# A change to a kernel

A Trainium2 kernel in raw Bass. Each change is traced through the code before it is run; then its result is given, and at the end why.

## The inputs

The reference program's inputs, by name, type and shape:

~~~text
x: float32 [50000, 128]
src: int32 [25000]
dst: int32 [25000]
edge_attr_128: float32 [25000, 128]
edge_type_1001: int32 [25000]
edge_weight: float32 [25000]
L0_gnn_W_self: float32 [2, 128, 128]
L0_gnn_b_self: float32 [2, 128]
L0_gnn_W_neigh: float32 [2, 128, 128]
L0_gnn_b_neigh: float32 [2, 128]
L0_gnn_layer_bias: float32 [2, 128]
L0_gnn_W_agg: float32 [128, 128]
L0_gnn_b_agg: float32 [128]
L1_gnn_W_lin: float32 [128, 128]
L1_gnn_b_lin: float32 [128]
L1_gnn_W_msg: float32 [128, 128]
L1_gnn_b_msg: float32 [128]
L1_gnn_W_upd: float32 [256, 128]
L1_gnn_b_upd: float32 [128]
L2_gnn_W1: float32 [256, 256]
L2_gnn_b1: float32 [256]
L2_gnn_ln_g: float32 [256]
L2_gnn_ln_b: float32 [256]
L2_gnn_W2: float32 [256, 128]
L2_gnn_b2: float32 [128]
L3_gnn_rel_emb: float32 [1001, 128]
L3_gnn_W1: float32 [128, 128]
L3_gnn_W2: float32 [128, 128]
L3_gnn_ln1_g: float32 [128]
L3_gnn_ln1_b: float32 [128]
L3_gnn_ln2_g: float32 [128]
L3_gnn_ln2_b: float32 [128]
~~~

## The kernel

This version passes the check below. Parts that the changes do not touch are left out, as marked.

~~~python
from contextlib import ExitStack
import concourse.bass as bass
from concourse import mybir
F32 = mybir.dt.float32
F16 = mybir.dt.float16
BF16 = mybir.dt.bfloat16
I32 = mybir.dt.int32
U16 = mybir.dt.uint16
ALU = mybir.AluOpType
ACT = mybir.ActivationFunctionType
AX_X = mybir.AxisListType.X
PE_ENGINE = mybir.EngineType.PE
ACT_ENGINE = mybir.EngineType.Activation
POOL_ENGINE = mybir.EngineType.Pool
P = 128
D = 128
N = 50000
E = 25000
NREL = 1001
HID = 256
K = 4
ROWS = K * P
GROUPS = -(-N // ROWS)
LAST_NODES = (N - (GROUPS - 1) * ROWS) // K
XROWS = GROUPS * ROWS
TILES = -(-E // P)
FULL_PARTS = E // TILES
REST = E - FULL_PARTS * TILES
BATCHES = TILES // K
STEPS = GROUPS + TILES - 1
FOURS = -(-STEPS // K)
CHUNKS = 7
PARTS_AT = (0, 13, 25, 37, BATCHES)
# ... lines 34 to 44 stand in the diff
RECORD = {"dst": FIELDS + D, "src": FIELDS}
SRC, DST, WEIGHT, TYPE, EDGE, DKEY, SKEY = range(7)
SLOPE = 0.2
EPS = 1e-5
BOTH = 4
SETTLE = None
IN_RANGE = "the table is built on the chip from counts of tiles and groups, which bound it"
def pipeline(engine, n, unroll, stages):
    ahead = min(item[1] for item in stages if item)
    stages = [item and (item[0], item[1] - ahead) for item in stages]
    lag_max = max(item[1] for item in stages if item)
    def step(j, u):
        for item in stages:
            if item is SETTLE:
                engine.drain()
                continue
# ... lines 61 to 69 left out
    def held(i, q, slot):
        if not isinstance(i, int) or i < n:
            stage(i, q, slot)
# ... lines 73 to 75 left out
def program(nc, t, out):
    ctx = ExitStack()
    with ctx:
        def sb(name, shape, dt=F32):
            return ctx.enter_context(nc.sbuf_tensor(name, shape, dt))
# ... lines 81 to 86 left out
        rec_d = {n: dram(f"records_by_{n}", (P * TILES, width), I32) for n, width in RECORD.items()}
# ... lines 88 to 91 left out
        rel_edge_d = dram("rel_of_edges", (P, TILES, D))
# ... lines 93 to 119 left out
        bmsg_k = sb("bmsg_k", [3 * K + 3, ROWS], BF16)
        b_hid = sb("b_hid", [P, HID])
        b_out = sb("b_out", [P, D])
        g3 = sb("g3", [P, 2, D])
        b3 = sb("b3", [P, 2, D])
        stat = sb("stat", [P, 3, K, 6])
        mv = sb("mv", [P, 3, 4, K, 2])
        shift = sb("shift", [P, 3, 4, K])
        rstd = sb("rstd", [P, 3, 4, K])
        vare = sb("vare", [P, 3, 4, K])
        negmean = sb("negmean", [P, 3, 4, K])
        neg_half = sb("neg_half", [P, K])
        pos_half = sb("pos_half", [P, 11])
        record = sb("record", [P, TILES, FIELDS], I32)
        place = {"src": sb("place_src", [P, TILES], I32)}
        sorted_by = {"dst": sb("sorted_by_dst", [P, TILES, FIELDS], I32)}
# ... lines 136 to 141 stand in the diff
        group_at = {"src": sb("group_at_src", [P, STEPS + 3])}
        pick0 = {"src": sb("pick0_src", [P, STEPS])}
        pick1 = {"src": sb("pick1_src", [TILES - P, STEPS])}
        early = -(-nc.sbuf_base // 64) * 64
        sorted_by["src"] = sb("sorted_by_src", [P, TILES, FIELDS], I32)
        keys_s = sb("keys_s", [P, TILES])
        keys_t0 = sb("keys_t0", [P, P])
        keys_t1 = sb("keys_t1", [TILES - P, P])
        base = -(-nc.sbuf_base // 64) * 64
        class Arena:
            def __init__(self, at):
                self.at = at
            def __call__(self, name, shape, dt=F32):
                size = {F32: 4, I32: 4, F16: 2, BF16: 2, U16: 2}[dt]
                for n in shape[1:]:
                    size *= n
# ... lines 158 to 160 left out
        front = Arena(base)
        total_row = {n: front(f"total_row_{n}", [1, GROUPS]) for n in ("dst", "src")}
        total_col = {n: front(f"total_col_{n}", [GROUPS, 1]) for n in ("dst", "src")}
        end_row_i = front("end_row_i", [1, GROUPS], I32)
        end_row_f = front("end_row_f", [1, GROUPS])
        end_col_i = front("end_col_i", [GROUPS, 1], I32)
# ... lines 167 to 170 left out
        tab_i = front("tab_i", [1, 4, STEPS + 3], I32)
        place["dst"] = front("place_dst", [P, TILES], I32)
        group_at["dst"] = front("group_at_dst", [P, STEPS + 3])
        pick0["dst"] = front("pick0_dst", [P, STEPS])
        pick1["dst"] = front("pick1_dst", [TILES - P, STEPS])
# ... lines 176 to 184 left out
        front.at = turned
        linked = front("linked_row", [GROUPS, ROWS], BF16)
        front.at = turned
# ... lines 188 to 197 left out
        src_i = front("src_i", [P, TILES], I32)
        dst_i = front("dst_i", [P, TILES], I32)
        type_i = front("type_i", [P, TILES], I32)
        weight = front("weight", [P, TILES])
        key_i = front("key_i", [P, TILES], I32)
        part_i = front("part_i", [P, TILES], I32)
        bin_f = front("bin_f", [P, TILES])
        low_f = {n: front(f"low_{n}", [P, TILES]) for n in ("dst", "src")}
        member = front("member", [P, MEMBERS, GROUPS], BF16)
        pause = front("pause", [P, 100])
        row = front("row", [P, ROW_RING, K, FIELDS + D], I32)
        counts_at = front.at
        in_eight = front("in_eight", [P, 8, GROUPS])
        counted_to, front.at = front.at, counts_at
        count = front("count", [GROUPS, ROWS])
        front.at = counted_to
        ahead = front("ahead", [P, 8, GROUPS])
        in_all = front("in_all", [P, GROUPS])
        total = front("total", [GROUPS, P])
        spot = front("spot", [P, TILES])
        spot_i = front("spot_i", [P, 28], I32)
        spot_p = front("spot_p", [P, 28], I32)
        spot_t = front("spot_t", [P, 28], I32)
        found = front("found", [P, 2, K, GROUPS])
# ... lines 222 to 234 stand in the diff
                self.hit_at, self.evac_at, self.end = at, held.at - (1 + pair) * evacs * ROWS * 4, held.at
# ... lines 236 to 246 stand in the diff
        sums = node("sums", [P, 8, ROWS])
        overlaid = node.at
        inv3 = node("inv3", [3, 8, ROWS], BF16)
        xres = node("xres", [P, 4, K, D])
        node.at = overlaid
        inv_all = node("inv_all", [P, 8, ROWS])
        sums2 = node("sums2", [P, 4, ROWS])
        loaded_to = node.at
        xT = node("xT", [P, 4, ROWS])
        nT = node("nT", [P, 4, ROWS])
        res = node("res", [P, 4, K, D])
        xout = node("xout", [P, 4, K, D])
        shared = node.at
        x2T = node("x2T", [P, 2, ROWS])
        above = node("above", [P, 2, ROWS])
        below = node("below", [P, 2, ROWS])
        aff = node("aff", [P, 8, K, D])
        node.at = shared
# ... lines 265 to 313 left out
        s_stage = sem("s_stage")
        rel_got = [sem(f"rel_got{b}") for b in range(4)]
        rel_put = [sem(f"rel_put{b}") for b in range(4)]
        pool_step = sem("pool_step")
        sp_step = sem("sp_step")
        class Count:
            def __init__(self, semaphore, base):
                self.sem, self.base = semaphore, base
            def __call__(self, n):
                return self.sem, self.base + n
        WINDOWS = {"l0a": ("dst", SRC, t["x"], "weight"), "l0b": ("dst", SRC, x1_d, "weight"),
                   "l1": ("src", DST, xa_d, "plain"),
                   "l3a": ("dst", SRC, xc_d, "rel"), "l3b": ("dst", SRC, x5_d, "rel")}
        BUFFERS = {name: paired if name == "l0a" else single for name in WINDOWS}
        def edge_totals(name):
            w = BUFFERS[name]
            rel_loads = 16 * (WINDOWS[name][3] == "rel")
            made = {"hit": STEPS, "msg": BATCHES, "zero": GROUPS, "step": STEPS, "out": GROUPS * (1 + w.pair), "free": BATCHES * w.pair,
                    "refl": BATCHES * (rel_loads > 0)}
            for b in range(4):
                made[f"got{b}"] = 64 * len(range(b, BATCHES, 4))
                made[f"rel{b}"] = rel_loads * len(range(b, BATCHES, 4))
                made[f"pair{b}"] = 16 * w.pair * len(range(b, BATCHES, 4))
            for b in range(w.evacs):
                made[f"st{b}"] = 16 * (1 + w.pair) * len(range(b, GROUPS, w.evacs))
            return made
        PHASES = ("d0", "d1", "d2", "d3a", "d3b")
        def node_totals(phase):
            front, late_a, late_b = {"d0": (3, 0, 0), "d1": (3, 1, 0), "d2": (4, 1, 0),
                                     "d3a": (2, 1, 0), "d3b": (2, 1, 1)}[phase]
            used = {"d0": "tx xT add iv nT mm below act",
                    "d1": "root0 tx xT add iv nT mm act x2 y res var rstd norm",
                    "d2": "root0 tx xT nT mm res var rstd xb txb xbT hm hc hst root1 hrs hn th hT ob o res2 o2 root2 rstd2 norm",
                    "d3a": "root0 iv nT mm aggr var rstd unit scaled norm act",
                    "d3b": "iv nT mm unit scaled shifted res2 norm"}[phase].split()
            made = {name: GROUPS for name in used}
            if phase == "d3b":
                made.update({name: GROUPS + BOTH for name in ("aggr", "moments", "roots", "shifts")})
            for slot in range(8):
                made[f"in{slot}"] = 16 * front * len(range(slot, GROUPS, 8))
            for slot in range(4):
                n = 16 * len(range(slot, GROUPS, 4))
                made[f"ra{slot}"] = late_a * n
                made[f"rb{slot}"] = late_b * n
                made[f"st{slot}"] = n
            return made
        handles, reached = {}, {}
        def counts(kind, totals):
            made = {}
            for name, total in totals.items():
# ... lines 364 to 368 left out
                made[name] = Count(handles[key], reached[key])
                reached[key] += total
            return made
# ... lines 372 to 379 left out
        def sums_stored(engine, phase, group=None):
            w, s = BUFFERS[FEEDS[phase]], edge_s[FEEDS[phase]]
            if group is not None:
                engine.wait_ge(*s[f"st{group % w.evacs}"](16 * (1 + w.pair) * (group // w.evacs + 1)))
                return
            for slot in range(w.evacs):
                engine.wait_ge(*s[f"st{slot}"](16 * (1 + w.pair) * len(range(slot, GROUPS, w.evacs))))
        def groups_out(engine, phase, groups):
            engine.wait_ge(*edge_s[FEEDS[phase]]["out"]((1 + BUFFERS[FEEDS[phase]].pair) * groups))
# ... lines 389 to 413 left out
        SORTS = ("dst", "src")
# ... lines 415 to 418 left out
        def attr_parts(b):
# ... lines 420 to 422 left out
            parts = [(held[lo:hi, :, :], whole[lo:hi, k:k + K, :]) for lo, hi in ((0, P - 16), (P - 16, FULL_PARTS))]
# ... lines 424 to 437 left out
        def _(sp):
            def held(semaphore, value):
                sp.wait_ge(semaphore, value)
                sp.sem_inc(sp_step, 1)
            sp.wait_ge(s_cdve, 1)
            for part, ap in edge_parts("dst", dst_i):
# ... lines 444 to 447 left out
            for b in range(BATCHES):
# ... lines 449 to 464 left out
            reload(sp, "dst")
            def rows_by_group(name):
                return inv_d[name].rearrange("(g a) n -> g a n", a=3)
            for at, name in enumerate(("l0", "l3")):
                sp.wait_ge(s_parts, at + 1)
                sp.dma_start(rows_by_group(name), parts[name][:, :, :]).then_inc(s_partst, 16)
            sp.wait_ge(s_parts, 3)
            sp.dma_start(inv_d["l1"], inverse[:, :]).then_inc(s_partst, 16)
            sp.wait_ge(s_parts, 4)
            for i in range(3):
                sp.dma_start(linked_d.rearrange("(g a k) p -> g a (k p)", a=3, k=K)[:, i, :], linked[:, :]).then_inc(s_partst, 16)
            sp.wait_ge(s_partst, 96)
            sp.wait_ge(s_relst, 16)
            sp.wait_ge(s_sorted, 16)
            stage_end(sp)
            def edges(name, n):
                stage_begin(sp, n)
                s = edge_s[name]
                if WINDOWS[name][3] == "rel":
                    for b in range(BATCHES):
                        if b >= 4:
                            sp.wait_ge(*s["refl"](b - 3))
                        sp.dma_start(rel[:, b % 4, :, :], rel_edge_d[:, b * K:(b + 1) * K, :]).then_inc(s[f"rel{b % 4}"].sem, 16)
                if BUFFERS[name].pair:
                    attr = rec_d["dst"].rearrange("(p k) f -> p k f", p=P)
# ... lines 490 to 496 stand in the diff
                    reload(sp, "src")
            def nodes(phase, front, front_free, late, ready, dest, lag):
                s = node_s[phase]
                sp.wait_ge(*edge_s[FEEDS[phase]]["step"](BUFFERS[FEEDS[phase]].free_below(loaded_to)))
                def fetch_rows(buf, table):
                    def fetch(i, slot, semaphore):
                        p = LAST_NODES if table.shape[0] == N and isinstance(i, int) and i == GROUPS - 1 else P
                        sp.dma_start(buf[0:p, slot, :, :], table[bass.ds(i * ROWS, p * K), :].rearrange("(p k) d -> p k d", k=K))\
                          .then_inc(semaphore, 16)
                    return fetch
                def fetch_block(buf, table, count):
                    def fetch(i, slot, semaphore):
                        sp.dma_start(buf[0:count, slot, :], table[bass.ds(i * count, count), :]).then_inc(semaphore, 16)
                    return fetch
                def fetch_row_to_all(buf, table):
                    def fetch(i, slot, semaphore):
                        sp.dma_start(buf[:, slot, :], table[bass.ds(i, 1), :].rearrange("a n -> (a n)").partition_broadcast(P))\
                          .then_inc(semaphore, 16)
                    return fetch
                KINDS = {"all": fetch_row_to_all, "rows": fetch_rows, "sums": lambda buf, table: fetch_block(buf, table, P),
                         "inv": lambda buf, table: fetch_block(buf, table, 3), "link": lambda buf, table: fetch_block(buf, table, 3 * K)}
                def load(i, q, slot):
# ... lines 519 to 525 left out
                    for kind, buf, table in front:
                        KINDS[kind](buf, table)(i, slot, s[f"in{slot}"].sem)
                def late_load(kind, buf, table, name, free):
                    def stage(i, q, slot):
                        if later(i, 4):
                            held(*s[free](i - 3))
                        KINDS[kind](buf, table)(i, slot % 4, s[f"{name}{slot % 4}"].sem)
# ... lines 533 to 538 left out
                pipeline(sp, GROUPS, 8, [(load, 0)] + [(late_load(*item[:-1]), item[-1]) for item in late] + [(store, lag)])
# ... lines 540 to 557 left out
        def _(pool):
            def held(semaphore, value):
                pool.wait_ge(semaphore, value)
                pool.sem_inc(pool_step, 1)
# ... lines 562 to 568 left out
            pool.affine_select(out=ident[:, :], in_=ident[:, :], compare_op=ALU.not_equal, fill=1.0, base=0,
                               pattern=[[-1, P]], channel_multiplier=1)
            pool.affine_select(out=below_p[:, :], in_=below_p[:, :], compare_op=ALU.is_ge, fill=1.0, base=0,
                               pattern=[[-1, P]], channel_multiplier=1)
            pool.affine_select(out=upto_p[:, :], in_=upto_p[:, :], compare_op=ALU.is_gt, fill=1.0, base=0,
                               pattern=[[-1, P]], channel_multiplier=1)
            pool.iota(node_of[:, :], pattern=[[1, K], [K, P]], base=0, channel_multiplier=0, allow_small_or_imprecise_dtypes=True)
            pool.iota(iota_t[:, :], pattern=[[1, STEPS + 3]], base=0, channel_multiplier=0, allow_small_or_imprecise_dtypes=True)
            pool.iota(iota_p[:, :], pattern=[[P, 2]], base=0, channel_multiplier=1, allow_small_or_imprecise_dtypes=True)
            pool.iota(iota_e[:, :], pattern=[[1, TILES]], base=0, channel_multiplier=TILES, allow_small_or_imprecise_dtypes=True)
            pool.drain().then_inc(s_const, 1)
            def scatter(name, rows):
                n = SORTS.index(name)
                for b in range(BATCHES):
                    if b >= 4:
                        held(s_scat[b % 4], base_of(n, b % 4) + 64 * (b // 4))
                    of = rows(b)
                    for k in range(b * K, b * K + K):
                        pool.indirect_dma_start(out=rec_d[name], out_offset=bass.IndirectOffsetOnAxis(ap=place[name][:, k:k + 1], axis=0),
                                                in_=of(k), in_offset=None)\
# ... lines 589 to 598 left out
                held(s_row[b % ROW_RING], rows_in(b))
                return lambda k: row[:, b % ROW_RING, k % K, :]
            def as_turned(b):
                if b == 0:
                    held(s_place, 14)
                held(*node_s["d0"]["tx"](2 * b + 1))
                return lambda k: record[:, k, :]
            def base_of(n, b):
                return n * 64 * len(range(b, BATCHES, 4))
            pool.wait_ge(s_rel_in, 16)
            pool.tensor_tensor(rel_sq[:, :, :], rel_in[:, :, :], rel_in[:, :, :], ALU.mult).then_inc(s_relsq, 1)
            pool.wait_ge(s_relss, 1)
            pool.tensor_tensor(rel_nm[:, :], rel_ss[:, :], pos_half[0:91, :], ALU.pow).then_inc(s_relnm, 1)
            scatter("dst", as_placed)
            stage_end(pool)
            def edges(name, n):
# ... lines 615 to 623 stand in the diff
                                skip_runtime_bounds_check_because=IN_RANGE)
                        held(s["step"].sem, free[j % 4] & 511)
# ... lines 626 to 632 stand in the diff
                s = node_s["d1"]
                held(*s["xT"](i + 1))
                held(*s[f"in{slot}"](48 * (q + 1)))
                pool.tensor_tensor(sums[:, slot, :], sums[:, slot, :], xT[:, slot % 4, :], ALU.add).then_inc(s["add"].sem, 1)
            def join(i, q, slot):
                s = node_s["d1"]
                held(*s["act"](i + 1))
                if later(i, 2):
                    held(*s["y"](i - 1))
                pool.tensor_tensor(x2T[:, slot % 2, :], above[:, slot % 2, :], below[:, slot % 2, :], ALU.subtract)\
                    .then_inc(s["x2"].sem, 1)
            def scale(phase, layer):
                s = node_s[phase]
                def stage(i, q, slot):
                    held(*s["unit"](i + 1))
                    pool.tensor_tensor(aff[:, slot, :, :], aff[:, slot, :, :],
                                       g3[:, layer:layer + 1, :].to_broadcast([P, K, D]), ALU.mult).then_inc(s["scaled"].sem, 1)
                return stage
# ... lines 651 to 671 left out
            def rel_rows(half):
# ... lines 673 to 675 left out
                for k in range(2 * (half % 2), 2 * (half % 2) + 2):
                    pool.indirect_dma_start(out=rel_get[:, b % 4, k, :], out_offset=None, in_=rel_d,
                                            in_offset=bass.IndirectOffsetOnAxis(ap=sorted_by["dst"][:, b * K + k, TYPE:TYPE + 1], axis=0))\
                        .then_inc(rel_got[b % 4], 16)
            def rel_store(b):
                held(rel_got[b % 4], 64 * (b // 4 + 1))
                pool.dma_start(rel_edge_d[:, b * K:(b + 1) * K, :], rel_get[:, b % 4, :, :]).then_inc(rel_put[b % 4], 16)
            def d2():
# ... lines 684 to 695 left out
                for b in range(4):
                    held(rel_put[b], 16 * len(range(b, BATCHES, 4)))
# ... lines 698 to 709 left out
            beside("d3a", ("scaled", "rstd"), lambda: pipeline(pool, GROUPS, 8, [(scale("d3a", 0), 8), (power("d3a", 0, "var", "rstd"), 6)]))
            edges("l3b", 5)
            pipeline(pool, GROUPS + BOTH, 8, [(up_to(GROUPS, scale("d3b", 1)), 8), (power_both, 6)])
# ... lines 713 to 716 left out
        def _(dve):
# ... lines 718 to 733 left out
            def members(name, nodes):
                dve.tensor_scalar(part_i[:, :], nodes[:, :], 9, None, ALU.arith_shift_right)
                dve.tensor_scalar(key_i[:, :], nodes[:, :], ROWS - 1, None, ALU.bitwise_and)
# ... lines 737 to 741 left out
                for c in range(4):
                    lo, n = K * PARTS_AT[c], K * (PARTS_AT[c + 1] - PARTS_AT[c])
                    at = member_at(name, lo)
                    if name == "src" and at < TILES:
                        dve.wait_ge(s_degree, at + n)
                    dve.tensor_tensor(member[:, at:at + n, :],
                                      iota_t[:, 0:GROUPS].rearrange("p (a b) -> p a b", a=1).to_broadcast([P, n, GROUPS]),
                                      bin_f[:, lo:lo + n].rearrange("p (k a) -> p k a", a=1).to_broadcast([P, n, GROUPS]), ALU.is_equal)\
# ... lines 750 to 766 left out
            def places(name):
# ... lines 768 to 781 left out
                for i in range(BATCHES):
                    j = i % CHUNKS
                    if i >= 2:
                        dve.wait_ge(s_moved, BATCHES * n + i - ((1, 3)[j] if j < 2 else 2) + 1)
# ... lines 786 to 791 left out
                    if j == CHUNKS - 1:
# ... lines 793 to 797 left out
                        dve.tensor_scalar(spot_p[:, :], spot_i[:, :], P - 1, None, ALU.bitwise_and)
# ... lines 799 to 806 left out
            def counts_of(name):
# ... lines 808 to 812 left out
                of = count[:, :].rearrange("g (k p) -> g k p", k=K)
                dve.tensor_tensor(of[:, 1:K, :], upto[:, 1:K, :], upto[:, 0:K - 1, :], ALU.subtract)
                dve.tensor_tensor(of[:, 0, 1:P], upto[:, 0, 1:P], upto[:, K - 1, 0:P - 1], ALU.subtract)
                dve.tensor_tensor(of[:, 0, 0:1], upto[:, 0, 0:1], upto[:, K - 1, P - 1:P], ALU.add)
# ... lines 817 to 833 left out
            def step_tables(name):
# ... lines 835 to 847 left out
                dve.tensor_scalar(past_ring[:, 0:BATCHES], iota_t[0:GROUPS, K - 1:K - 1 + TILES:K], end_col[:, 0:1], None, ALU.is_ge)
# ... lines 849 to 852 left out
                dve.tensor_copy(group_at[name][:, :], ps[:, 7, 0:STEPS + 3])
                dve.tensor_tensor(ring_tab[name][:, 0:BATCHES], ps[0:1, 7, STEPS + 3:STEPS + 3 + BATCHES], iota_t[0:1, K:K + TILES:K], ALU.add)
                dve.drain()
                dve.tensor_tensor(tile_at[:, :], iota_t[:, :], group_at[name][:, :], ALU.subtract)
                dve.drain()
                dve.tensor_scalar(pick0[name][:, :], tile_at[:, 0:STEPS], iota_p[:, 0:1], None, ALU.is_equal)
                dve.tensor_scalar(pick1[name][:, :], tile_at[0:TILES - P, 0:STEPS], iota_p[0:TILES - P, 1:2], None, ALU.is_equal)
                dve.tensor_copy(tab_i[:, 0, :], tile_at[0:1, :])
                dve.tensor_copy(tab_i[:, 1, :], group_at[name][0:1, :])
                dve.drain()
                dve.tensor_scalar(tab_i[:, 2, :], tab_i[:, 0, :], RING - 1, None, ALU.bitwise_and)
                dve.tensor_scalar(tab_i[:, 3, :], tab_i[:, 0, :], 2, None, ALU.arith_shift_right)
                dve.tensor_scalar(wait_tab[name][:, :, 1], tab_i[:, 1, K - 1:STEPS + 3:K], 1, GROUPS, ALU.add, ALU.min)
                dve.drain()
                dve.tensor_scalar(wait_tab[name][:, :, 0], tab_i[:, 3, K - 1:STEPS + 3:K], 1, BATCHES, ALU.add, ALU.min)
                dve.tensor_copy(step_tab[name][:, :, 0:K], tab_i[:, 2, :].rearrange("a (q j) -> a q j", j=K))
# ... lines 869 to 874 stand in the diff
                dve.wait_ge(s_sorted, 16 * (n + 1))
                dve.tensor_copy(keys_s[:, :], sorted_by[name][:, :, (DKEY, SKEY)[n]].bitcast(F32)).then_inc(s_tab3, 1)
                dve.wait_ge(s_tab4, n + 1)
                dve.tensor_copy(keys_t0[:, :], ps[:, 6, 0:P])
                dve.tensor_copy(keys_t1[:, :], ps[0:TILES - P, 6, P:2 * P])
                dve.drain().then_inc(s_tab3, 1)
            def nodes_of_steps(name):
                n = SORTS.index(name)
                dve.wait_ge(s_tab5, n + 1)
                dve.scalar_tensor_tensor(out=node_at[name][:, :], in0=group_at[name][:, 0:STEPS], scalar=-float(ROWS), in1=ps[:, 7, 0:STEPS],
                                         op0=ALU.mult, op1=ALU.add)
                dve.drain()
            dve.wait_ge(s_dst, 32)
            members("dst", dst_i)
            records()
            dve.wait_ge(s_relsq, 1)
            dve.reduce_sum(rel_ss[:, :], rel_sq[:, :, :], axis=AX_X).then_inc(s_relss, 1)
            places("dst")
            dve.memset(zeros[:, :], 0.0)
            dve.memset(ones_bf[:, :], 1.0)
            dve.memset(past_ring[:, :], 0.0)
            for name in SORTS:
                dve.memset(ring_tab[name][:, :], 0)
# ... lines 898 to 903 stand in the diff
            dve.tensor_copy(w_c1[:, :], ps[:, 0, 0:D])
            dve.tensor_copy(w_c2[:, :], ps[:, 0, D:2 * D])
            dve.tensor_tensor(brow[:, 0, BUPD:BUPD + D], ps[0:1, 0, 2 * D:3 * D], brow_upd[:, :], ALU.add)
            dve.tensor_copy(brow[:, 0, BMSG:BMSG + D], ps[0:1, 0, 3 * D:4 * D])
            dve.drain()
            dve.tensor_tensor(brow[:, 0, :], brow[:, 0, :], brow[:, 1, :], ALU.add)
            dve.tensor_tensor(b_l0b[:, :], col3[:, 0:1], col3[:, 1:2], ALU.add)
            dve.drain()
            dve.tensor_tensor(brow[:, 0, :], brow[:, 0, :], brow[:, 2, :], ALU.add)
            dve.tensor_tensor(b_l0b[:, :], b_l0b[:, :], col3[:, 2:3], ALU.add)
            dve.drain()
            dve.tensor_scalar(b_below[:, :], b_l0b[:, :], -SLOPE, None, ALU.mult)
            for i in range(3):
                dve.tensor_copy(bparts[:, i, :], brow[:, i % 2, :])
                dve.drain()
                if i < 2:
# ... lines 920 to 928 left out
                              rel_ss[:, :].rearrange("p (r a) -> p r a", a=1).to_broadcast([91, 11, D]), ALU.mult)\
               .then_inc(s_relok, 1)
            members("src", src_i)
            places("src")
            counts_of("dst")
            in_parts("l0", 1.0, 1.0)
            in_parts("l3", 0.0, 1.0)
            step_tables("src")
            counts_of("src")
            in_parts("l1", 0.0, 1.0)
            dve.tensor_scalar(linked[:, :], count[:, :], 1.0, None, ALU.min).then_inc(s_parts, 1)
            keys_of_tiles("dst")
            nodes_of_steps("dst")
            stage_end(dve)
            def edges(name, n):
                stage_begin(dve, n)
# ... lines 945 to 951 stand in the diff
                        if i >= HITS:
                            dve.wait_ge(*s["step"](i - HITS + 1))
                        dve.tensor_scalar(hit[:, i % HITS, :], node_of[:, :], node_at[by][:, i:i + 1], None, ALU.is_equal)\
                           .then_inc(s["hit"].sem, 1)
                    made[0] = max(made[0], min(upto, STEPS))
                def four(buf, b):
                    return buf[:, (b * K) % RING:(b * K) % RING + K, :]
                def upper(buf, b):
                    return buf[:, (b * K) % RING:(b * K) % RING + K, 1:2 * D:2]
                hits(32)
                for b in range(BATCHES):
                    dve.wait_ge(*s[f"got{b % 4}"](64 * (b // 4 + 1)))
                    if kind == "weight":
                        dve.tensor_tensor(four(got, b), four(got, b),
                                          sorted_by[by][:, b * K:b * K + K, WEIGHT:WEIGHT + 1].bitcast(F32).to_broadcast([P, K, D]), ALU.mult)
                        dve.drain()
# ... lines 968 to 974 stand in the diff
                            at = (b * K + k) % RING
                            last = dve.scalar_tensor_tensor(out=got[:, at, :], in0=rel[:, b % 4, k, :], scalar=dot4[:, b % 2, k:k + 1],
                                                            in1=got[:, at, :], op0=ALU.mult, op1=ALU.add)
                        last.then_inc(s["refl"].sem, 1)
                        dve.drain()
                    if w.pair:
                        dve.wait_ge(*s[f"pair{b % 4}"](16 * (b // 4 + 1)))
                    for n in range(1 + w.pair):
                        dve.tensor_tensor(four(w.rest[n], b), four(w.got[n], b), upper(w.got_hi[n], b), ALU.subtract)
                    dve.drain()
# ... lines 985 to 991 stand in the diff
            def row_stats(*items, behind=1):
                def rows(n, buf, given):
                    def stage(i, q, slot):
                        for there in given:
                            dve.wait_ge(*there(i + 1))
                        for k in range(K):
                            dve.bn_stats(stat[:, n, k, :], buf[:, slot % buf.shape[1], k, :])
                    return stage
                def halves(n):
                    def stage(i, q, slot):
                        for k in range(K):
                            dve.bn_aggr(mv[:, n, slot % 4, k, :], stat[:, n, k, :])
                    return stage
                def moments(n, done):
                    def stage(i, q, slot):
                        at = slot % 4
# ... lines 1008 to 1139 left out
        def _(act):
# ... lines 1141 to 1154 left out
            def edges(name, n):
                stage_begin(act, n)
                s = edge_s[name]
                by = WINDOWS[name][0]
                w = BUFFERS[name]
                halves = ((0, sum_d[name]), (1, sum_d["l2"]))[0:1 + w.pair]
# ... lines 1161 to 1166 left out
                for g in range(GROUPS):
                    slot = g % w.evacs
                    if g % 4 == 0:
                        _, done = nc.values_load_multi_w_load_instructions(
                            group_tab[by][0:1, g:g + 4], engines=[ACT_ENGINE], min_val=1, max_val=STEPS,
                            skip_runtime_bounds_check_because=IN_RANGE)
                    if g >= w.evacs:
                        act.wait_ge(*s[f"st{slot}"](16 * len(halves) * (g // w.evacs)))
# ... lines 1175 to 1182 left out
            def norm(phase, dest, done, free, rows=None, n=0, ready="rstd", behind=0):
                rows = res if rows is None else rows
                s = node_s[phase]
                ring = dest.shape[1]
                def stage(i, q, slot):
                    at = slot % 4
                    act.wait_ge(*s[ready](i + 1 + behind))
                    if later(i, ring):
                        if free:
                            act.wait_ge(*s[free](i - ring + 1))
                        else:
                            act.wait_ge(*s[f"st{at}"](16 * (2 * q + slot // 4)))
                    for k in range(K):
                        last = act.activation(dest[:, slot % ring, k, :], rows[:, slot % rows.shape[1], k, :], ACT.Identity,
                                              bias=shift[:, n, at, k:k + 1], scale=rstd[:, n, at, k:k + 1])
                    last.then_inc(s[done].sem, 1)
                return stage
            def moments(phase, norms, done):
                s = node_s[phase]
                def stage(i, q, slot):
                    at = slot % 4
                    act.wait_ge(*s["aggr"](i + 1))
                    act.activation(negmean[:, norms, at, :], mv[:, norms, at, :, 0], ACT.Copy, scale=-1.0)
# ... lines 1206 to 1214 left out
            def d0():
                s = node_s["d0"]
                def negative(i, q, slot):
# ... lines 1218 to 1220 left out
                    act.activation(below[:, slot % 2, :], ps[:, 4 + slot % 4, :], ACT.Relu, scale=-SLOPE).then_inc(s["below"].sem, 1)
                pipeline(act, GROUPS, 8, [(negative, 7), (copy_xT(s), 3)])
            def d1():
                s = node_s["d1"]
                def leaky(i, q, slot):
# ... lines 1226 to 1229 left out
                    act.activation(below[:, slot % 2, :], ps[:, 4 + slot % 2, :], ACT.Relu, bias=b_below[:, :], scale=-SLOPE)\
                       .then_inc(s["act"].sem, 1)
                pipeline(act, GROUPS, 8, [(leaky, 7), (copy_xT(s), 3), (norm("d1", xout, "norm", None), 13)])
            def d2():
# ... lines 1234 to 1239 left out
                def silu(i, q, slot):
# ... lines 1241 to 1243 left out
                    for h in range(2):
                        last = act.activation(hidT[:, slot % 2, h, :], ps[:, 6 + h, :], ACT.Silu, bias=ln_b[:, h:h + 1], scale=ln_g[:, h:h + 1])
# ... lines 1246 to 1281 left out
        def _(pe):
# ... lines 1283 to 1287 left out
            def moved(name):
                n = SORTS.index(name)
                for i in range(BATCHES):
                    pe.wait_ge(s_member, 4 * n + part_of(i) + 1)
                    h = i % CHUNKS % 2
                    last = pe.matmul(ps[:, 2 + h, 0:K * GROUPS], ident_bf[:, :], four_members(name, i), start=(i < 2),
                                     stop=(i >= BATCHES - 2), skip_group_check=True)
                    if i == BATCHES - 1:
# ... lines 1296 to 1312 left out
                for i in range(BATCHES):
                    pe.wait_ge(s_spot, BATCHES * n + i + 1)
# ... lines 1315 to 1346 left out
            pe.wait_ge(s_cdve, 3)
            moved("dst")
            step_tables("dst")
            pe.wait_ge(s_win, 16 * len(small_loads))
            pe.matmul(ps[:, 0, 0:D], w_linT[:, :], w_upd[:, 0, :], start=True, stop=True, skip_group_check=True)
            pe.matmul(ps[:, 0, D:2 * D], w_msgT[:, :], w_upd[:, 1, :], start=True, stop=True, skip_group_check=True)
            pe.matmul(ps[0:1, 0, 2 * D:3 * D], b_lin[:, :], w_upd[:, 0, :], start=True, stop=True, skip_group_check=True)
            pe.matmul(ps[0:1, 0, 3 * D:4 * D], b_msg[:, :], w_upd[:, 1, :], start=True, stop=True, skip_group_check=True).then_inc(s_comb, 1)
            moved("src")
            step_tables("src")
            counted(2 * TILES)
            keys_of_tiles("dst")
            nodes_of_steps("dst")
            pe.wait_ge(s_brow, 16 * (3 + 6 * K))
            stage_end(pe)
            def edges(name, n):
# ... lines 1363 to 1379 stand in the diff
                        for part in (w.got_hi[h][:, bass.ds(slot, 1), 1:2 * D:2], w.rest_hi[h][:, bass.ds(slot, 1), 1:2 * D:2],
                                     w.tail[h][:, bass.ds(slot, 1), 0:D]):
                            last = pe.matmul(into, part.rearrange("p a d -> p (a d)"), w.hit[:, i % w.hits, :], start=False, stop=False,
# ... lines 1383 to 1389 stand in the diff
                    pe.wait_ge(s["msg"].sem, ready & 63)
                    pe.wait_ge(s["zero"].sem, clear & 127)
# ... lines 1392 to 1398 stand in the diff
                    keys_of_tiles("src")
            def first(i):
                return isinstance(i, int) and i == 0
            def transposes(s, phase, front):
                def stage(i, q, slot):
                    if first(i):
                        groups_out(pe, phase, GROUPS - 2)
                    pe.wait_ge(*s[f"in{slot}"](16 * front * (q + 1)))
                    if later(i, 2):
                        pe.wait_ge(*s["xT"](i - 1))
                    for k in range(K):
                        last = pe.transpose(ps[:, 2 + slot % 2, k * P:(k + 1) * P], xin[:, slot, k, :], ident[:, :])
                    last.then_inc(s["tx"].sem, 1)
                return stage
            def spread(s, bank, front, phase=None):
                def stage(i, q, slot):
# ... lines 1415 to 1421 left out
            def bias(bank, lo, n, width):
                pe.matmul(ps[:, bank, 0:ROWS], ones_bf[:, :],
                          bias3[:, lo:lo + width].rearrange("p (a d) -> p a d", a=1).to_broadcast([P, n, width]),
# ... lines 1425 to 1584 left out
~~~

## The check

Each version is built for the chip and then run in the instruction-level simulator with its race detector on. The run must end, and the outputs must be finite and agree with the reference within bounds. A version can fail by a data race, a semaphore race, a deadlock, NaN or inf, wrong values, a read of memory that it has not written, or a refusal by the build. The simulator fills memory that was never written with NaN and refuses most reads of bytes that still belong to an earlier tile.

## Change 1, to the kernel above

~~~diff
--- before.py
+++ after.py
@@ -34,11 +34,12 @@
 MEMBERS = TILES + K * PARTS_AT[2]
 NO_NODE = 60000.0
 BANKS = 4
-RING = 16
-HITS = 100
+RING = 32
+HITS = 84
+RING_PAIR = 16
 HITS_PAIR = 96
 EVAC_PAIR = 3
-NEED = 104 - RING
+NEED = 104
 EVAC = 4
 ROW_RING = 8
 FIELDS = 8
@@ -136,6 +137,7 @@
         node_at = {n: sb(f"node_at_{n}", [P, STEPS]) for n in ("dst", "src")}
         link3 = sb("link3", [3 * K + 3, 8, P], BF16)
         step_tab = {n: sb(f"step_tab_{n}", [1, FOURS, 2 * K], I32) for n in ("dst", "src")}
+        pair_tab = sb("pair_tab", [1, FOURS, 2 * K], I32)
         wait_tab = {n: sb(f"wait_tab_{n}", [1, FOURS, 2], I32) for n in ("dst", "src")}
         group_tab = {n: sb(f"group_tab_{n}", [1, 104], I32) for n in ("dst", "src")}
         ring_tab = {n: sb(f"ring_tab_{n}", [1, 56], I32) for n in ("dst", "src")}
@@ -222,13 +224,13 @@
         low_hit = front("low_hit", [P, 4, ROWS], BF16)
         parts = {n: front(f"parts_{n}", [GROUPS, 3, ROWS], BF16) for n in ("l0", "l3")}
         class Window:
-            def __init__(self, name, at, hits, evacs, pair):
+            def __init__(self, name, at, ring, hits, evacs, pair):
                 held = Arena(at)
-                self.hits, self.evacs, self.pair = hits, evacs, pair
+                self.ring, self.hits, self.evacs, self.pair = ring, hits, evacs, pair
                 self.hit = held(f"hit{name}", [P, hits, ROWS], BF16)
-                self.got = [held(f"got{name}{n}", [P, RING, D]) for n in range(1 + pair)]
-                self.rest = [held(f"rest{name}{n}", [P, RING, D]) for n in range(1 + pair)]
-                self.tail = [held(f"tail{name}{n}", [P, RING, 2 * D], BF16) for n in range(1 + pair)]
+                self.got = [held(f"got{name}{n}", [P, ring, D]) for n in range(1 + pair)]
+                self.rest = [held(f"rest{name}{n}", [P, ring, D]) for n in range(1 + pair)]
+                self.tail = [held(f"tail{name}{n}", [P, ring, 2 * D], BF16) for n in range(1 + pair)]
                 self.evac = [held(f"evac{name}{n}", [P, evacs, ROWS]) for n in range(1 + pair)]
                 self.got_hi = [buf[:, :, :].bitcast(BF16) for buf in self.got]
                 self.rest_hi = [buf[:, :, :].bitcast(BF16) for buf in self.rest]
@@ -236,11 +238,11 @@
             def free_below(self, end):
                 first, last = (base - self.hit_at) // (2 * ROWS), -(-(end - self.hit_at) // (2 * ROWS))
                 return 1 + max(i for i in range(STEPS) if first <= i % self.hits < last)
-        single = Window("", base, HITS, EVAC, False)
-        paired = Window("_pair", early, HITS_PAIR, EVAC_PAIR, True)
+        single = Window("", base, RING, HITS, EVAC, False)
+        paired = Window("_pair", early, RING_PAIR, HITS_PAIR, EVAC_PAIR, True)
         late = Arena(single.end)
         rel = late("rel", [P, 4, K, D])
-        prod = late("prod", [P, K, D])
+        prod = late("prod", [P, 2, D])
         dot4 = late("dot4", [P, 2, K])
         node = Arena(base)
         xin = node("xin", [P, 8, K, D])
@@ -490,7 +492,7 @@
                     for b in range(BATCHES):
                         if b >= 4:
                             sp.wait_ge(*s["free"](b - 3))
-                        at = b * K % RING
+                        at = b * K % RING_PAIR
                         sp.dma_start(paired.got[1][:, at:at + K, :].bitcast(I32), attr[:, b * K:b * K + K, FIELDS:FIELDS + D])\
                           .then_inc(s[f"pair{b % 4}"].sem, 16)
                 if name == "l0b":
@@ -615,9 +617,10 @@
                 stage_begin(pool, n)
                 s = edge_s[name]
                 by, field, table, kind = WINDOWS[name]
+                ring = BUFFERS[name].ring
                 for b in range(BATCHES):
-                    if b >= 4:
-                        j = b - 4
+                    if b >= ring // K:
+                        j = b - ring // K
                         if j % 4 == 0:
                             _, free = nc.values_load_multi_w_load_instructions(
                                 ring_tab[by][0:1, j:j + 4], engines=[POOL_ENGINE], min_val=1, max_val=STEPS + 1,
@@ -626,7 +629,7 @@
                         if BUFFERS[name].pair:
                             pool.sem_inc(s["free"].sem, 1)
                     for k in range(b * K, b * K + K):
-                        pool.indirect_dma_start(out=BUFFERS[name].got[0][:, k % RING, :], out_offset=None, in_=table,
+                        pool.indirect_dma_start(out=BUFFERS[name].got[0][:, k % ring, :], out_offset=None, in_=table,
                                                 in_offset=bass.IndirectOffsetOnAxis(ap=sorted_by[by][:, k, field:field + 1], axis=0))\
                             .then_inc(s[f"got{b % 4}"].sem, 16)
             def add_x(i, q, slot):
@@ -869,6 +872,9 @@
                 dve.tensor_scalar(tab_i[:, 0, :], tab_i[:, 1, :], BANKS - 1, None, ALU.bitwise_and)
                 dve.drain()
                 dve.tensor_copy(step_tab[name][:, :, K:2 * K], tab_i[:, 0, :].rearrange("a (q j) -> a q j", j=K))
+                if name == "dst":
+                    dve.tensor_scalar(pair_tab[:, :, 0:K], step_tab[name][:, :, 0:K], RING_PAIR - 1, None, ALU.bitwise_and)
+                    dve.tensor_copy(pair_tab[:, :, K:2 * K], tab_i[:, 0, :].rearrange("a (q j) -> a q j", j=K))
                 dve.drain()
             def keys_of_tiles(name):
                 n = SORTS.index(name)
@@ -898,6 +904,7 @@
                 dve.memset(group_tab[name][:, :], 0)
                 dve.memset(step_tab[name][:, :, :], 0)
                 dve.memset(wait_tab[name][:, :, :], 0)
+            dve.memset(pair_tab[:, :, :], 0)
             step_tables("dst")
             dve.wait_ge(s_win, 16 * len(small_loads))
             dve.wait_ge(s_comb, 1)
@@ -945,7 +952,7 @@
                 s = edge_s[name]
                 by, field, table, kind = WINDOWS[name]
                 w = BUFFERS[name]
-                hit, got, HITS = w.hit, w.got[0], w.hits
+                hit, got, HITS, RING = w.hit, w.got[0], w.hits, w.ring
                 made = [0]
                 def hits(upto):
                     for i in range(made[0], min(upto, STEPS)):
@@ -968,7 +975,7 @@
                     if kind == "rel":
                         dve.wait_ge(*s[f"rel{b % 4}"](16 * (b // 4 + 1)))
                         for k in range(K):
-                            dve.tensor_tensor_reduce(out=prod[:, k, :], in0=got[:, (b * K + k) % RING, :], in1=rel[:, b % 4, k, :], scale=-2.0,
+                            dve.tensor_tensor_reduce(out=prod[:, k % 2, :], in0=got[:, (b * K + k) % RING, :], in1=rel[:, b % 4, k, :], scale=-2.0,
                                                      scalar=0.0, op0=ALU.mult, op1=ALU.add, accum_out=dot4[:, b % 2, k:k + 1])
                         dve.drain()
                         for k in range(K):
@@ -985,7 +992,7 @@
                     for n in range(1 + w.pair):
                         last = dve.tensor_tensor(four(w.tail[n], b)[:, :, 0:D], four(w.rest[n], b), upper(w.rest_hi[n], b), ALU.subtract)
                     last.then_inc(s["msg"].sem, 1)
-                    hits(min(32 + 18 * (b + 1), b * K + K + NEED))
+                    hits(min(32 + 18 * (b + 1), max(b * K + K + NEED - RING, b * K + HITS - 4)))
                 hits(STEPS)
                 if name == "l0b":
                     keys_of_tiles("src")
@@ -1363,17 +1370,18 @@
                 stage_begin(pe, n)
                 s = edge_s[name]
                 by = WINDOWS[name][0]
-                def numbers(table, q, lo, hi):
+                w = BUFFERS[name]
+                steps = pair_tab if w.pair else step_tab[by]
+                def numbers(q, lo, hi):
                     return nc.values_load_multi_w_load_instructions(
-                        table[by][0:1, q, lo:hi], engines=[PE_ENGINE], min_val=0, max_val=TILES,
+                        steps[0:1, q, lo:hi], engines=[PE_ENGINE], min_val=0, max_val=TILES,
                         skip_runtime_bounds_check_because=IN_RANGE)[1]
                 def waits_of(q):
                     return nc.values_load_multi_w_load_instructions(
                         wait_tab[by][0:1, q:q + 2, :].rearrange("a q f -> a (q f)"), engines=[PE_ENGINE], min_val=0, max_val=TILES,
                         skip_runtime_bounds_check_because=IN_RANGE)[1]
-                w = BUFFERS[name]
                 def products(i, slot, bank):
-                    slot = nc.s_assert_within(slot, 0, RING - 1, skip_runtime_bounds_check_because=IN_RANGE)
+                    slot = nc.s_assert_within(slot, 0, w.ring - 1, skip_runtime_bounds_check_because=IN_RANGE)
                     bank = nc.s_assert_within(bank, 0, BANKS - 1, skip_runtime_bounds_check_because=IN_RANGE)
                     for h in range(1 + w.pair):
                         into = ps[:, BANKS * h:BANKS * h + BANKS, :][:, bass.ds(bank, 1), :].rearrange("p a n -> p (a n)")
@@ -1383,7 +1391,7 @@
                                              skip_group_check=True)
                     last.then_inc(s["step"].sem, 1)
                 waits = waits_of(0)
-                of = numbers(step_tab, 0, 0, 2 * K)
+                of = numbers(0, 0, 2 * K)
                 for q in range(FOURS):
                     ready, clear = waits[2 * (q % 2):2 * (q % 2) + 2]
                     pe.wait_ge(*s["hit"](min(K * q + K, STEPS)))
@@ -1392,7 +1400,7 @@
                     for j in range(min(K, STEPS - K * q)):
                         products(K * q + j, of[j], of[K + j])
                     if q + 1 < FOURS:
-                        of = numbers(step_tab, q + 1, 0, 2 * K)
+                        of = numbers(q + 1, 0, 2 * K)
                         if q % 2:
                             waits = waits_of(q + 1)
                 if name == "l0b":
~~~

### Trace

1. Hunks in order.
- Constants: `RING` 16 to 32, `HITS` 100 to 84, new `RING_PAIR = 16`, `NEED` 88 to 104.
- New SBUF table `pair_tab` [1, FOURS, 8] I32.
- `Window` takes `ring`, which sizes `got`, `rest`, `tail`. `single` gets 32, `paired` gets 16. `prod` shrinks from K to 2 rows.
- SP: the pair load indexes modulo `RING_PAIR`.
- Pool: the gather's slot and free wait use `BUFFERS[name].ring`; semaphores stay `got{b % 4}`.
- DVE: `pair_tab` is memset and filled; local `RING`; `prod[:, k % 2, :]`; a new `hits` bound.
- PE: slot numbers come from `pair_tab` or `step_tab`; the slot assert uses `w.ring - 1`.

2. Sizes. GROUPS = 98, TILES = 196, BATCHES = 49, STEPS = 293, FOURS = 74. The single window holds 84*1024 = 86016 bytes of hits, 3*16384 = 49152 of got/rest/tail and 8192 of evac: 143360, against 135168 before. `prod` gives back 1024; `pair_tab` adds 74*8*4 = 2368. The start `base` depends on omitted allocations, so no total can be formed.

3. Are all of `pair_tab`'s bytes written and right? `step_tab[..., 0:K]` is copied from `tab_i[:, 2, :]`, the tile ANDed with 31. After that copy comes `dve.drain()`, then `pair_tab[:, :, 0:K]` takes `& 15` of it. Tile 20 gives 20, then 4, the slot of `k % 16`. Columns K:2K come from `tab_i[:, 0, :]` after the same drain. 74*4 = 296 = STEPS + 3, so every quad is covered. A drain follows, and only "dst" is paired. Both operands are I32 in SBUF on DVE, on one partition. The stage boundary that already passes `step_tab` to PE follows these writes. The memset stands before `step_tables("dst")`, whose body drains before the fill.

4. Slot agreement. In `l0a`, Pool writes `k % 16`, SP writes `b * K % 16`, DVE's local `RING` is 16 and PE uses `pair_tab`. In `l0b`, `l1`, `l3a`, `l3b` Pool, DVE and PE use 32; the assert permits 0..31. Batch 8 lands in slots 0..3 and waits for `ring_tab[0]`, the step count that ends batch 0's use. For b = 48, j = 40, and `ring_tab[by][0:1, 40:44]` is inside 56 columns. `free` is loaded at j = 0 before its first use.

5. Can the new `hits` bound deadlock? Single: the bound is max(4b + 76, 4b + 80) = 4b + 80, or 32 + 18(b + 1) if smaller. Its last hit, i = 4b + 79, waits for step 4b - 4, whose last index 4b - 5 lies in quad b - 2 and needs message batches up to b - 2, already made. In the other direction, got of b + 1 waits for batch b - 7: last tile 4b - 25, at most group 97, hence step index 4b + 72. Rounded up to a quad this is at most 4b + 76 hits, below 4b + 80. At b = 7 the ramp gives 32 + 144 = 176, over the bound 108, so the bound rules. Paired: max(4b + 92, 4b + 92), the old value. No cycle appears in these counts.

6. Overlay with node buffers. `loaded_to` = base + 16384 + 16384 + 16384 + 8192 = base + 57344, wholly inside the 86016 bytes of hits. `free_below` gives last = 56; 292 % 84 = 40 < 56, so it returns 293, which `step` reaches. The early loads thus touch no `got` row. `xout` spans 81920..90112 and now reaches `got`. Its writer ACT acts on results that depend on `tx`, which PE raises after its transposes, issued behind all edge matmuls; PE matmuls complete in program order. The later part of the node arena is in omitted lines.

7. Which waits protect a gather's data? Pool issues four `indirect_dma_start` per batch, each `.then_inc(s[f"got{b % 4}"].sem, 16)`. DVE waits `got{b % 4}` at base + 64 * (b // 4 + 1). Before the change, `if b >= 4` held batch 4 until PE had ended batch 0's steps. PE's steps come after `msg`, and `msg` comes after DVE's wait on got0 at 64. So only one batch could be adding to each semaphore.

8. With ring = 32 the hold is `if b >= ring // K`, that is b >= 8. In `l0b`, batches 0..7 go out with no wait between them. On got0: batch 0 adds 4*16 = 64 and batch 4 adds 4*16 = 64, both outstanding. DVE's first wait asks base + 64. Does something force batch 0's 64 to come first? The Trainium skill's DMA page says DMAs through one queue are not ordered in completion, that each of 16 engines posts its own +1, and that two DMAs in flight on one semaphore let early completions of the later one fill the count of the earlier. For example, 60 from batch 0 and 4 from batch 4 satisfy the wait while a row of batch 0 has not landed.

9. Does another line close it? `edge_totals` still makes `got{b}` for b in range(4) only, 64 * len(range(b, 49, 4)): got0 totals 832. Totals are right; intermediate values are not tied to a batch. In mid-run, batch 12 waits for batch 4's steps only, so batches 8 and 12 can overlap on got0, where the wait for 8 is 192. At the tail, 44 and 48 share got0 likewise. The other rings follow one semaphore per slot: `in{slot}` has 8 for 8 slots, `s_row[b % ROW_RING]` eight for eight. `l0a` with ring 16 keeps b >= 4 and stays sound. The fault therefore starts in `l0b` and recurs in `l1`, `l3a`, `l3b`.

10. `prod` with two rows: k = 0 and k = 2 write the same row on DVE with no drain between. Nobody reads `prod`; the useful result is `dot4[:, b % 2, k]`, distinct per k. These are write-after-write on one engine whose queue is strict FIFO; the Trainium skill does not say whether consecutive writes may overlap. It stays an open, lesser risk and comes only in `l3a`, well after `l0b`.

11. Rel loads keep four buffers, `rel{b % 4}` and the `refl` wait at b >= 4, so they do not share the fault of step 8.

12. Weighing. Tables, slots and hit counts hold together; space cannot be totalled. The first expected fault is in `l0b`: increments of batches b and b + 4 on one `got` semaphore are unordered with the wait for b. It is present on every schedule as a missing order, and a detector should name it as a semaphore race. Stale rows in `got` would be its consequence, and the `prod` rewrite ranks behind. Survival would need the simulator to treat Pool's gathers as completing in order.

Verdict before the run: it fails with a semaphore race (chance of passing: 13 in 100).

### Result

The version failed with a semaphore race.

~~~text
SemaphoreRace: DVE (I-21176) waits for semaphore $169 e_got0 >= 896, which can be met by Pool (I-9280) (incremented it to 848), Pool (I-9283) (incremented it to 864), Pool (I-9286) (incremented it to 880), Pool (I-9289) (incremented it to 896) and also by Pool (I-9286) (incremented it to 880), Pool (I-9289) (incremented it to 896), Pool (I-9328) (incremented it to 912), Pool (I-9331) (incremented it to 928): on hardware the wait may pass after either.
~~~

## Trying a fix

Step 8 found it. With `l0a`'s 832 as base, `e_got0 >= 896` is `l0b`'s wait for batch 0. I-9280 to I-9289 are batch 0's gathers; I-9328 and I-9331, reaching 912 and 928, are batch 4's, which no wait orders behind batch 0.

~~~diff
--- before.py
+++ after.py
@@ -620,4 +620,6 @@
                 ring = BUFFERS[name].ring
                 for b in range(BATCHES):
+                    if b >= 4:
+                        held(*s[f"got{b % 4}"](64 * (b // 4)))
                     if b >= ring // K:
                         j = b - ring // K
~~~

Pool now issues batch b only after batch b - 4 has landed, so every later increment on a `got` semaphore follows those that DVE's wait counted. The ring stays 32, and no semaphore or space is added. The new wait needs only DMAs already issued, so it closes no cycle. Two risks may have been hidden: `prod` rewritten without a drain between k = 0 and k = 2, and node buffers now lying over `got`. Chance of passing: 77 in 100.

The patched version failed with a data race.

~~~text
RaceCondition: Single-core race (core 0)
WRITE(prod_124) without proper synchronization with prior op WRITE(prod_124) which is DVE instruction #7123, but this WRITE is only synchronized with DVE instructions through #7090.
Prior Instruction I-30216 : DVE TENSOR_TENSOR_REDUCE wait:S[e_rel0]>=16 out=[dt.float32@prod_124_set:[[256, 128], [1, 128]], dt.float32@dot4_125_set:[[8, 128], [1, 1]]] in=[dt.float32@got0_110_set:[[4096, 128], [1, 128]], dt.float32@rel_123_set:[[2048, 128], [1, 128]], 0, -2] isa_opcode=174 verify=True op_name=TENSOR_TENSOR_REDUCE rd1_en=True subdim=0 shape=CustomDveShape.TTSS imm2=0.0 row=1 perf_max=0 stateful=False 
[cut]
~~~

### A second try, on top of the first

The first fault is gone: the run passes `l0b` and `l1`, and the `prod` slip that it hid shows. I-30216, DVE #7123, waits `e_rel0 >= 16`, so it is k = 0 of batch 0 in `l3a`. `hits(32)` issues 32 comparisons just before it, #7091 to #7122, which agrees with synchronization only through #7090. The message is cut before the second writer; with `prod[:, k % 2, :]` that is likely k = 2, which rewrites row 0 with no drain after k = 0. Rows 1 and 3 clash alike. Four rows never did within a batch. With two rows of `prod` kept, the repair needs an order between the pairs. A drain before k = 2 gives it for both rows and keeps the smaller `prod`; restoring four rows would spend 1024 bytes that the larger window may need.

~~~diff
--- before.py
+++ after.py
@@ -978,4 +978,6 @@
                         dve.wait_ge(*s[f"rel{b % 4}"](16 * (b // 4 + 1)))
                         for k in range(K):
+                            if k == 2:
+                                dve.drain()
                             dve.tensor_tensor_reduce(out=prod[:, k % 2, :], in0=got[:, (b * K + k) % RING, :], in1=rel[:, b % 4, k, :], scale=-2.0,
                                                      scalar=0.0, op0=ALU.mult, op1=ALU.add, accum_out=dot4[:, b % 2, k:k + 1])
~~~

The drain finishes k = 0 and k = 1 before k = 2 and k = 3 reuse their rows, and the drain already printed after the loop orders batch b against b + 1. `dot4` keeps one column per k. No space, semaphore or count changes, and a drain waits only on DVE itself. What remains is a fault later in `l3a`, `d3a` or `l3b`, such as node buffers over `got`; the printed waits suggest none. Chance of passing: 86 in 100.

The patched version passed the check.

The run confirms that the wait and the drain suffice under the check; the wait was run without the drain and failed on `prod`, the drain was not run without the wait, and the patched version was not run on a chip. The wait cures the semaphore race but gives up part of the deeper prefetch: batch b waits until b - 4 has landed. In `l0a` that wait adds nothing to the `free` hold. The drain gives the check the order that it wants; as no printed line reads `prod`, it may change no value that is used. "Rows 1 and 3 clash alike" is false: k = 1 and k = 3 share row 1.

## Why change 1 failed

The deciding rule is in the first message and in the Trainium skill's DMA page: two DMAs in flight on one semaphore can meet a wait early. Before the change `if b >= 4` held batch 4 until PE had done batch 0's steps, which follow DVE's wait. By that page a chip could be harmed too, since DVE could read stale rows (not run).

The second fault has a rule of its own, shown by the second message: the check wants an order even between two DVE writes of the same bytes, and issue order alone does not give it. With K rows in `prod`, no row was written twice in a batch, and the drain after the loop parted the batches. No printed line reads `prod`, so this message shows a missing order and no wrong value.

The trace in hindsight. Steps 7 to 9 decided the first failure, and for the true cause.

Step 10 is false in "comes only in `l3a`": `l3b` is also of kind "rel" and runs the same reduce. Its doubt about two rows of `prod` was, for the check, no lesser risk: it failed the second run, once the first fault was gone. The strict FIFO that it names did not satisfy the check. Whether consecutive writes need an order is not open for the check: the second message settles it.

The patched version keeps the hit counts of step 5 and the overlay of step 6, and its run ended with agreeing outputs, so neither broke the check there. Step 6 rests the order of `xout` on `tx`, but `node_totals` gives `d3a` and `d3b` no `tx`; the order there rests on lines that are left out. Steps 2 and 6 rested partly on omitted allocations and said so; that the build went through shows that the space sufficed.

To carry over. When a ring of DMA destinations is deepened, recount how many batches the free wait now lets be in flight, and check that the completion semaphores, their totals and their waits fit the new depth, or that a wait still parts the batches that share one. When a scratch buffer is shrunk, look for writes that now share a row with no order between them, even if nothing reads it.
